# A change to a kernel

A Trainium2 kernel in raw Bass. Each change is traced through the code before it is run; then its result is given, and at the end why.

## The inputs

The reference program's inputs, by name, type and shape:

~~~text
x: float32 [4, 1024, 1024]
ctx_2048: float32 [4, 1024, 1024]
L0_xattn_w: float32 [1024]
L0_xattn_u: float32 [1024]
L0_ffn_router_w: float32 [8, 1024]
L0_ffn_w1: float32 [8, 1024, 256]
L0_ffn_w2: float32 [8, 256, 1024]
L0_ffn_w3: float32 [8, 1024, 256]
~~~

## The kernel

This version passes the check below. Parts that the changes do not touch are left out, as marked.

~~~python
from contextlib import ExitStack
import concourse.bass as bass
from concourse import mybir
ALU = mybir.AluOpType
ACT = mybir.ActivationFunctionType
AX_X = mybir.AxisListType.X
F32 = mybir.dt.float32
BF16 = mybir.dt.bfloat16
I32 = mybir.dt.int32
U32 = mybir.dt.uint32
P = 128
EPS = 1e-5
U_CAP = 50.0
DMA = 16
class Signal:
    def __init__(self, handle):
        self.handle, self.count = handle, 0
class Streams:
    def __init__(self, engines):
        self.lists = {e: [] for e in engines}
        self.passed = {}
    def put(self, engine, instruction, signal=None, by=1):
        self.lists[engine].append((instruction, signal, by))
        if signal is None:
            return None
        signal.count += by
        return signal, signal.count
    def wait(self, engine, *marks):
        for mark in marks:
            if mark is None:
                continue
            signal, value = mark
            if self.passed.get((engine, signal), 0) < value:
                self.passed[engine, signal] = value
                self.lists[engine].append((None, signal, value))
    def emit(self, name, engine):
        for instruction, signal, number in self.lists[name]:
            if instruction is None:
                engine.wait_ge(signal.handle, number)
                continue
            made = instruction(engine)
            if signal is not None:
                made.then_inc(signal.handle, number)
def wkv_moe(nc, x, ctx, decay, bonus, router, w1, w2, w3, out):
    B, T, D = x.shape
    E, _, FF = w1.shape
    TOPK = 2
    TOKENS = B * T
    UNIT = 512
    UT = UNIT // P
    UNITS = TOKENS // UNIT
    PER_ROW = T // UNIT
    J = D // P
    GROUPS = 2
    GT = TOKENS // GROUPS
    GTILES = GT // P
    GUNITS = UNITS // GROUPS
    KT = GT * TOPK // P + E - 1
    REGION = GT // P + 1
    GREG = E * REGION
    FC = FF // P
# ... lines 62 to 65 left out
    sorted_x = nc.dram_tensor("sorted_x", [GROUPS * GREG * P, D], BF16, kind="Internal").ap()
    expert_y = [nc.dram_tensor(f"expert_y{g}", [KT * P, D], BF16, kind="Internal").ap() for g in range(GROUPS)]
    residual = nc.dram_tensor("residual", [TOKENS, D], F32, kind="Internal").ap()
    with ExitStack() as stack:
        def sb(name, shape, dt):
            return stack.enter_context(nc.sbuf_tensor(name, shape, dt))
        def sig(name):
            return Signal(stack.enter_context(nc.semaphore(name)))
        w13_sb = sb("w13_sb", [P, E * J * 2 * FF], BF16)
        w2_sb = sb("w2_sb", [P, E * FC * D], BF16)
        XUNITS, NSLOTS = 3, 6
        XSLOTS = XUNITS * UT
# ... lines 78 to 80 left out
        ND = 3
# ... lines 82 to 87 left out
        LATE = UT * D * 2 // (J * 2 * FF)
        x_third = w13_sb[:, (E - LATE) * J * 2 * FF:].bitcast(F32).rearrange("p (i d) -> p i d", i=UT)
        assert UNITS % XUNITS == XUNITS - 1
        def x_unit(u):
            k = u % XUNITS
            return x_third if k == XUNITS - 1 else x_sb[:, k * UT:(k + 1) * UT, :]
        def x_tile(t):
            return x_unit(t // UT)[:, t % UT, :]
        ident = sb("ident", [P, P], F32)
        zero_b = sb("zero_b", [P, D], BF16)
# ... lines 98 to 136 left out
        TAB = GTILES * (1 + TOPK) + 4 * E + KT * (4 + 2 * E)
        tab = sb("tab", [P, TAB], F32)
        XS, YB, PICKS = 8, 4, NSLOTS // TOPK
# ... lines 140 to 150 left out
        CB = len(res_slots)
        bank = [stack.enter_context(nc.psum_tensor(f"bank{i}", [P, 512], F32)) for i in range(8)]
        ps_e, ps_b, ps_x, ps_v, ps_score, ps_small = bank[0], bank[1], bank[2:4], bank[4:6], bank[6], bank[7]
        s_const, s_setup_dma, s_setup_pe, s_setup_dve, s_setup_act = map(
            sig, ("s_const", "s_setup_dma", "s_setup_pe", "s_setup_dve", "s_setup_act"))
        s_x = [sig(f"s_x_in{i}") for i in range(XSLOTS)]
        s_v = [sig(f"s_v_in{i}") for i in range(2 * UT)]
        s_spill = [sig(f"s_spill{i}") for i in range(2)]
        s_stats, s_norm1, s_nmr1, s_exp, s_ev, s_ev_dve = map(
            sig, ("s_stats", "s_norm1", "s_nmr1", "s_exp", "s_ev", "s_ev_dve"))
        s_te, s_tv, s_tx, s_router, s_back = map(sig, ("s_te", "s_tv", "s_tx", "s_router", "s_back"))
        s_scan, s_den, s_num, s_log, s_inv, s_y, s_x1t, s_x1 = map(
            sig, ("s_scan", "s_den", "s_num", "s_log", "s_inv", "s_y", "s_x1t", "s_x1"))
        s_sum_xy, s_x1t_act = sig("s_sum_xy"), sig("s_x1t_act")
        s_route, s_norm2, s_nmr2, s_soft, s_weight, s_xn, s_rank = map(
            sig, ("s_route", "s_norm2", "s_nmr2", "s_soft", "s_weight", "s_xn", "s_rank"))
        s_scatter = [sig(f"s_scatter{i}") for i in range(NSLOTS)]
        s_pad, s_w13 = sig("s_pad"), sig("s_w13")
        s_w2 = sig("s_w2")
        s_table, s_total = sig("s_table"), sig("s_total")
        s_xs = [sig(f"s_xs{i}") for i in range(XS)]
        s_h, s_silu, s_gate, s_ht, s_htc, s_yp, s_ya, s_yd = map(
            sig, ("s_h", "s_silu", "s_gate", "s_ht", "s_htc", "s_yp", "s_ya", "s_yd"))
        s_yout = [sig(f"s_yout{i}") for i in range(YB)]
# ... lines 175 to 178 left out
        S = Streams(("sync", "gpsimd", "scalar", "vector", "tensor"))
        put, wait = S.put, S.wait
        def diagonal(tile, compare, fill):
            made = put("gpsimd", lambda g: g.memset(tile[:, :], 1.0 - fill), s_const)
            wait("gpsimd", made)
            return put("gpsimd", lambda g: g.affine_select(
                out=tile[:, :], in_=tile[:, :], compare_op=compare, fill=fill, base=0,
                pattern=[[-1, P]], channel_multiplier=1), s_const)
# ... lines 187 to 249 left out
        def load_w13(e, part):
            w = (w1, w3)[part]
            return put("gpsimd", lambda g: g.dma_start(
                w13[:, e, :, part * FF:(part + 1) * FF], w[e].rearrange("(c p) f -> p c f", p=P)), s_w13, DMA)
        def load_w2(e):
            return put("gpsimd", lambda g, e=e: g.dma_start(
                w2v[:, e, :, :], w2[e].rearrange("(c p) d -> p c d", p=P)), s_w2, DMA)
        x_in, v_in, stat, nrm, nmr, e_in, ev_in = {}, {}, {}, {}, {}, {}, {}
        te, tv, tx, den, num, inv, ym, x1t, x1m, routed_pe = {}, {}, {}, {}, {}, {}, {}, {}, {}, {}
        carried, scanned, added, spilled, squared, xn_m, scattered, copied_scores, route = (
            {}, {}, {}, {}, {}, {}, {}, {}, {})
        TENSOR_ADDS = (0, 1, 2, 3, 4, 5)
        N = UNITS * J
        def load_x(t):
            wait("sync", spilled.get(t // UT - XUNITS), xn_m.get(t - XSLOTS))
            x_in[t] = put("sync", lambda s: s.dma_start(x_tile(t), x_rows[t * P:(t + 1) * P, :]),
                          s_x[t % XSLOTS], DMA)
        def load_ctx(t):
            u, i = divmod(t, UT)
            wait("sync", tv.get((u - 2) * J + J - 1))
            v_in[t] = put("sync", lambda s: s.dma_start(ek_all[u % 2][:, 1, i, :], ctx_rows[t * P:(t + 1) * P, :]),
                          s_v[t % (2 * UT)], DMA)
        def first_norm(t):
            k = t % XSLOTS
            wait("vector", x_in[t], nmr.get(t - XSLOTS), nrm.get(t - XSLOTS))
            for h in range(2):
                mark = put("vector", lambda v, h=h: v.bn_stats(stats[:, t % 2, 6 * h:6 * h + 6],
                                                               x_tile(t)[:, h * 512:(h + 1) * 512]), s_stats)
            wait("vector", mark)
            stat[t] = put("vector", lambda v: v.bn_aggr(mv[:, k, :], stats[:, t % 2, :]), s_stats)
        def first_std(t):
            k = t % XSLOTS
            wait("scalar", stat[t], const, nmr.get(t - XSLOTS))
            mark = put("scalar", lambda a: a.activation(norm1[:, k, 0:1], mv[:, k, 1:2], ACT.Ln,
                                                        bias=eps_sb[:, 0:1]), s_norm1)
            wait("scalar", mark)
            nrm[t] = put("scalar", lambda a: a.activation(norm1[:, k, 1:2], norm1[:, k, 0:1], ACT.Exp,
                                                          scale=-0.5), s_norm1)
            wait("gpsimd", nrm[t], e_in.get((t - XSLOTS, 1)))
            nmr[t] = put("gpsimd", lambda g: g.tensor_scalar(norm1[:, k, 2:3], mv[:, k, 0:1], norm1[:, k, 1:2],
                                                             -1.0, ALU.mult, ALU.mult), s_nmr1)
        def half(h):
            return slice(h * D // 2, (h + 1) * D // 2)
        def exponential(t, h):
            u, i, k = t // UT, t % UT, t % XSLOTS
            wait("scalar", nmr[t], tv.get((u - 2) * J + J - 1))
            e_in[t, h] = put("scalar", lambda a: a.activation(
                ek_all[u % 2][:, 0, i, half(h)], x_tile(t)[:, half(h)], ACT.Exp,
                bias=norm1[:, k, 2:3], scale=norm1[:, k, 1:2]), s_exp)
        def weigh_ctx(t, h, engine="gpsimd", signal=s_ev):
            u, i = divmod(t, UT)
            wait(engine, e_in[t, h], v_in[t])
            buf = ek_all[u % 2]
            ev_in[t, h] = put(engine, lambda g: g.tensor_tensor(
                buf[:, 1, i, half(h)], buf[:, 0, i, half(h)], buf[:, 1, i, half(h)], ALU.mult), signal)
        def turn(n):
            u, j = divmod(n, J)
            buf = ek_all[u % 2]
            for part, (dst, marks, free, done, s) in enumerate((
                    (ps_e, e_in, den.get(n - 1), te, s_te), (ps_v[n % 2], ev_in, num.get(n - 2), tv, s_tv))):
                wait("tensor", const, free)
                if j % (J // 2) == 0:
                    wait("tensor", *(marks[u * UT + i, j // (J // 2)] for i in range(UT)))
                for i in range(UT):
                    done[n] = put("tensor", lambda t, i=i, dst=dst, part=part: t.transpose(
                        dst[:, i * P:(i + 1) * P], buf[:, part, i, j * P:(j + 1) * P], ident[:, :]),
                        s if i == UT - 1 else None)
        def turn_x(n):
            u, j = divmod(n, J)
            wait("tensor", x1t.get(n - 2))
            for i in range(UT):
                tx[n] = put("tensor", lambda t, i=i: t.matmul(
                    ps_x[n % 2][:, i * P:(i + 1) * P], x_unit(u)[:, i, j * P:(j + 1) * P], ident[:, :],
                    is_transpose=True, start=(i == 0), stop=(i == UT - 1 and not on_tensor(n)),
                    skip_group_check=True), s_tx if i == UT - 1 else None)
        def scan_exp(n):
            if (n // J) % PER_ROW:
                carried[n] = put("vector", lambda v: v.tensor_copy(
                    scan_sb[:, n % 2, :, 0:1], state[:, n % J, :].unsqueeze(2)), s_scan)
            scan(n, 0, ps_e, te[n])
        def scan(n, part, src, turned_m):
            j, first = n % J, (n // J) % PER_ROW == 0
            sums = scan_sb[:, n % 2, part, :]
            wait("vector", turned_m, carried.get(n))
            if first:
                put("vector", lambda v: v.tensor_copy(sums[:, 0:1], src[:, 0:1]), s_scan)
            scanned[n, part] = put("vector", lambda v: v.tensor_tensor_scan(
                out=sums[:, 1:UNIT + 1], data0=decay_k[:, j:j + 1].to_broadcast([P, UNIT]), data1=src[:, :],
                initial=0.0 if first else sums[:, 0:1], op0=ALU.mult, op1=ALU.add), s_scan)
        def add_bonus(n, part, src, dst, signal):
            j = n % J
            wait("vector", scanned[n, part])
            return put("vector", lambda v: v.scalar_tensor_tensor(
                out=dst[:, n % ND, :], in0=src[:, :], scalar=bonus_k[:, j:j + 1],
                in1=scan_sb[:, n % 2, part, 0:UNIT], op0=ALU.mult, op1=ALU.add), signal)
        def make_den(n):
            scan(n, 1, ps_v[n % 2], tv[n])
            wait("vector", ym.get(n - ND))
            den[n] = add_bonus(n, 0, ps_e, den_sb, s_den)
        def make_num(n):
            wait("vector", added.get(n - ND))
            num[n] = add_bonus(n, 1, ps_v[n % 2], num_sb, s_num)
            if (n // J) % PER_ROW < PER_ROW - 1:
                put("vector", lambda v: v.tensor_copy(
                    state[:, n % J, :].unsqueeze(2), scan_sb[:, n % 2, :, UNIT:UNIT + 1]), s_scan)
        def divide(n):
            j = n % J
            wait("scalar", den[n])
            mark = put("scalar", lambda a: a.activation(den_sb[:, n % ND, :], den_sb[:, n % ND, :], ACT.Ln,
                                                        scale=scale_k[:, j:j + 1]), s_log)
            wait("scalar", mark)
            inv[n] = put("scalar", lambda a: a.activation(den_sb[:, n % ND, :], den_sb[:, n % ND, :], ACT.Exp,
                                                          bias=shift_k[:, j:j + 1], scale=-1.0), s_inv)
        def quotient(n):
            wait("gpsimd", inv[n], num[n])
            ym[n] = put("gpsimd", lambda g: g.tensor_tensor(num_sb[:, n % ND, :], num_sb[:, n % ND, :],
                                                            den_sb[:, n % ND, :], ALU.mult), s_y)
        def on_tensor(n):
            return (n + 2) % J in TENSOR_ADDS
        def add_residual(n):
            wait("vector", tx[n], ym[n], routed_pe.get(n - 2), router_summed, summed)
            x1t[n] = added[n] = put("vector", lambda v: v.tensor_tensor(
                x1t_sb[:, n % 2, :], ps_x[n % 2][:, :], num_sb[:, n % ND, :], ALU.add), s_x1t)
        def accumulate(n):
            wait("tensor", ym[n])
            added[n] = put("tensor", lambda t: t.matmul(
                ps_x[n % 2][:, :], ident[:, :], num_sb[:, n % ND, :], start=False, stop=True,
                skip_group_check=True), s_sum_xy)
        def keep_sum(n):
            wait("scalar", added[n], routed_pe.get(n - 2), summed)
            x1t[n] = put("scalar", lambda a: a.activation(x1t_sb[:, n % 2, :], ps_x[n % 2][:, :], ACT.Copy),
                         s_x1t_act)
        def turn_back(n):
            u, j = divmod(n, J)
            wait("tensor", x1t[n], x1m.get(n - 1))
            if j == 0:
                wait("tensor", copied_scores.get(u - 1))
            for i in range(UT):
                put("tensor", lambda t, i=i: t.matmul(
                    ps_score[:, i * R1:(i + 1) * R1], x1t_sb[:, n % 2, i * P:(i + 1) * P],
                    router_t[:, j, :], start=(j == 0 and i == 0), stop=(j == J - 1), skip_group_check=True))
            for i in range(UT):
                routed_pe[n] = put("tensor", lambda t, i=i: t.transpose(
                    ps_b[:, i * P:(i + 1) * P], x1t_sb[:, n % 2, i * P:(i + 1) * P], ident[:, :]),
                    s_back if i == UT - 1 else None)
        def keep_x1(n):
            u, j = divmod(n, J)
            wait("scalar", routed_pe[n])
            x1m[n] = put("scalar", lambda a: a.activation(
                x_unit(u)[:, :, j * P:(j + 1) * P],
                ps_b[:, :].rearrange("p (i c) -> p i c", i=UT), ACT.Copy), s_x1)
        def spill(u):
            wait("sync", x1m[u * J + J - 1])
            spilled[u] = put("sync", lambda s: s.dma_start(
                residual[u * UNIT:(u + 1) * UNIT, :].rearrange("(i p) d -> p i d", p=P), x_unit(u)),
                s_spill[u % 2], DMA)
        def second_mean(u):
            wait("vector", routed_pe[u * J + J - 1], xn_m.get((u - 1) * UT + UT - 1))
            copied_scores[u] = put("vector", lambda v: v.tensor_copy(
                sc_sb[:, :, :], ps_score[:, 0:UT * R1].rearrange("p (i e) -> p i e", i=UT)), s_route)
            wait("vector", copied_scores[u])
            route["mean", u] = put("vector", lambda v: v.tensor_scalar(negmean[:, :], sc_sb[:, :, E], -1.0 / D,
                                                                       None, ALU.mult), s_route)
        def square(t):
            u, i = divmod(t, UT)
            wait("scalar", x1m[u * J + J - 1], route["mean", u], scattered.get(t - NSLOTS))
            squared[t] = put("scalar", lambda a: a.activation(
                xn_sb[:, t % NSLOTS, :], x_tile(t), ACT.Square, bias=negmean[:, i:i + 1],
                accum_out=sumsq[:, i:i + 1]), s_norm2)
        def second_std(u):
            wait("scalar", squared[u * UT + UT - 1], route.get(("soft", u - 1)))
            if u == UNITS - 1:
                put("scalar", lambda a: a.preload_act_table_set("natural_log_exp_and_others"))
            mark = put("scalar", lambda a: a.activation(norm2[:, 0, :], sumsq[:, :], ACT.Ln, scale=1.0 / D,
                                                        bias=eps_sb[:, 0:1]), s_norm2)
            wait("scalar", mark)
            route["std", u] = put("scalar", lambda a: a.activation(norm2[:, 1, :], norm2[:, 0, :], ACT.Exp,
                                                                   scale=-0.5), s_norm2)
            wait("gpsimd", route["std", u])
            route["nmr", u] = put("gpsimd", lambda g: g.tensor_tensor(norm2[:, 2, :], negmean[:, :], norm2[:, 1, :],
                                                                      ALU.mult), s_nmr2)
        def best_two(u):
            wait("vector", route["mean", u], route.get(("gap", u - 1)))
            for i in range(UT):
                mark = put("vector", lambda v, i=i: v.scalar_tensor_tensor(
                    out=score[:, i, :], in0=router_sum[:, :], scalar=negmean[:, i:i + 1],
                    in1=sc_sb[:, i, 0:E], op0=ALU.mult, op1=ALU.add), s_route)
            wait("vector", mark)
            for i in range(UT):
                mark = put("vector", lambda v, i=i: v.max(top[:, i, :], score[:, i, :]), s_route)
            wait("vector", mark)
            for i in range(UT):
                mark = put("vector", lambda v, i=i: v.max_index(top_i[:, i, :], top[:, i, :], score[:, i, :]),
                           s_route)
            route["best", u] = mark
        def choices(u):
            wait("vector", route["best", u])
            mark = put("vector", lambda v: v.tensor_copy(
                top_f[:, :, :], top_i[:, :, 0:TOPK].rearrange("p i k -> p k i")), s_route)
            wait("vector", mark)
            put("vector", lambda v: v.tensor_copy(
                expert_sb[:, u * UT:(u + 1) * UT, :], top_f[:, :, :].rearrange("p k i -> p i k")), s_route)
            for k in range(TOPK):
                mark = put("vector", lambda v, k=k: v.tensor_tensor(
                    chosen[:, k, :, :], iota_e[:, :].unsqueeze(1).to_broadcast([P, UT, E]),
                    top_f[:, k, :].unsqueeze(2).to_broadcast([P, UT, E]), ALU.is_equal), s_route)
            wait("vector", mark, route.get(("rank", u - 1)))
            mark = put("vector", lambda v: v.tensor_tensor(mask_b[:, :, :], chosen[:, 0, :, :], chosen[:, 1, :, :],
                                                           ALU.add), s_route)
            g = u % GUNITS
# ... lines 460 to 479 left out
        def normed_row(t):
            u, i = divmod(t, UT)
            wait("scalar", route["nmr", u], squared[t])
            xn_m[t] = put("scalar", lambda a: a.activation(
                xn_sb[:, t % NSLOTS, :], x_tile(t), ACT.Identity, bias=norm2[:, 2, i:i + 1],
                scale=norm2[:, 1, i:i + 1]), s_xn)
        def score_gap(u):
            wait("gpsimd", route["std", u], route["best", u])
            mark = put("gpsimd", lambda g: g.tensor_tensor(gap[:, 0, :], top[:, :, 1], top[:, :, 0], ALU.subtract),
                       s_soft)
            wait("gpsimd", mark)
            route["gap", u] = put("gpsimd", lambda g: g.tensor_tensor(gap[:, 0, :], gap[:, 0, :], norm2[:, 1, :],
                                                                      ALU.mult), s_soft)
# ... lines 493 to 522 left out
        def scatter(t, k):
            wait("gpsimd", route["rows", t // UT], xn_m[t])
            scattered[t] = put("gpsimd", lambda q: q.indirect_dma_start(
                out=sorted_x, out_offset=bass.IndirectOffsetOnAxis(ap=place_i[:, t, k:k + 1], axis=0),
                in_=xn_sb[:, t % NSLOTS, :], in_offset=None), s_scatter[t % NSLOTS], DMA)
        def count_group(g):
            u = (g + 1) * GUNITS - 1
            wait("tensor", route["place", u], route["mask", u])
            route["total", g] = put("tensor", lambda t: t.matmul(
                ps_small[:, 0:E], ones_b[:, :], before_cnt[:, GUNITS, :], start=True, stop=True), s_total)
        def pad_rows(g):
            wait("vector", route["total", g])
            route["counted", g] = put("vector", lambda v: v.tensor_copy(cnt_sb[:, g, :], ps_small[:, 0:E]), s_table)
            wait("vector", route["counted", g])
            mark = put("vector", lambda v: v.scalar_tensor_tensor(
                out=pad_f[:, :], in0=cnt_sb[:, g, :], scalar=float(g * GREG * P), in1=iota_p[:, :],
                op0=ALU.add, op1=ALU.add), s_table)
            wait("vector", mark)
            route["pad rows", g] = put("vector", lambda v: v.tensor_copy(pad_i[:, g, :], pad_f[:, :]), s_table)
        def pad_expert(g, e):
            wait("gpsimd", route["pad rows", g])
            route["pad", g] = put("gpsimd", lambda q: q.indirect_dma_start(
                out=sorted_x, out_offset=bass.IndirectOffsetOnAxis(ap=pad_i[:, g, e:e + 1], axis=0),
                in_=zero_b[:, :], in_offset=None), s_pad, DMA)
        def group_scattered(g):
            last = (g + 1) * GTILES
            return [scattered[t] for t in range(last - NSLOTS, last)]
        def table_steps(g):
            M = REGION - 1
            o = [0]
            def space(shape):
                size = 1
                for s in shape:
                    size *= s
                a = tab[:, o[0]:o[0] + size]
                o[0] += size
                return a.rearrange("p (a b) -> p a b", b=shape[-1]) if len(shape) > 1 else a
            C = GTILES * TOPK
            steps, tiles, upto, one, kk, past, row, exp_, used, move, shift, products = (
                space((M,)), space((E,)), space((E,)), space((E,)), space((KT,)), space((KT, E)), space((KT,)),
                space((KT,)), space((KT,)), space((E,)), space((C,)), space((KT * E,)))
            over, same, prod = (products[:, 0:n * m].rearrange("p (a b) -> p a b", b=m)
                                for n, m in ((E, M), (C, E), (KT, E)))
            assert o[0] <= TAB
            made = []
            def constants():
                wait("gpsimd", route.get(("table", g - 1)), route["counted", g])
                put("gpsimd", lambda q: q.iota(steps, pattern=[[P, M]], base=0, channel_multiplier=0,
                                               allow_small_or_imprecise_dtypes=True), s_const)
                put("gpsimd", lambda q: q.memset(one, 1.0), s_const)
                made.append(put("gpsimd", lambda q: q.iota(kk, pattern=[[1, KT]], base=0, channel_multiplier=0,
                                                           allow_small_or_imprecise_dtypes=True), s_const))
            rows_i = place_i[:, g * GTILES:(g + 1) * GTILES, :].rearrange("p t k -> p (t k)")
            group_experts = expert_sb[:, g * GTILES:(g + 1) * GTILES, :].rearrange("p t k -> p (t k)")
            arithmetic = [
                lambda v: v.tensor_tensor(over, cnt_sb[:, g, :].unsqueeze(2).to_broadcast([P, E, M]),
                                          steps.unsqueeze(1).to_broadcast([P, E, M]), ALU.is_gt),
                lambda v: v.tensor_reduce(tiles, over, AX_X, ALU.add),
                lambda v: v.tensor_tensor_scan(out=upto, data0=one, data1=tiles, initial=0.0,
                                               op0=ALU.mult, op1=ALU.add),
                lambda v: v.tensor_tensor(past, kk.unsqueeze(2).to_broadcast([P, KT, E]),
                                          upto.unsqueeze(1).to_broadcast([P, KT, E]), ALU.is_ge),
                lambda v: v.tensor_reduce(exp_, past, AX_X, ALU.add),
                lambda v: v.tensor_tensor(move, upto, tiles, ALU.subtract),
                lambda v: v.scalar_tensor_tensor(out=move, in0=move, scalar=float(P), in1=region_row[:, g, :],
                                                 op0=ALU.mult, op1=ALU.subtract),
                lambda v: v.tensor_tensor(same, group_experts.unsqueeze(2).to_broadcast([P, C, E]),
                                          iota_e[:, :].unsqueeze(1).to_broadcast([P, C, E]), ALU.is_equal),
                lambda v: v.tensor_tensor(same, same, move.unsqueeze(1).to_broadcast([P, C, E]), ALU.mult),
                lambda v: v.tensor_reduce(shift, same, AX_X, ALU.add),
                lambda v: v.tensor_scalar(tiles, tiles, -1.0, float(REGION), ALU.mult, ALU.add),
                lambda v: v.tensor_tensor(prod, past, tiles.unsqueeze(1).to_broadcast([P, KT, E]), ALU.mult),
                lambda v: v.tensor_reduce(row, prod, AX_X, ALU.add),
                lambda v: v.tensor_tensor(row, row, kk, ALU.add),
                lambda v: v.tensor_scalar(used, exp_, float(E), None, ALU.is_lt),
                lambda v: v.tensor_tensor(row, row, used, ALU.mult),
                lambda v: v.tensor_scalar(table_i[:, g, 0, :], row, float(P), float(g * GREG * P),
                                          ALU.mult, ALU.add),
                lambda v: v.tensor_scalar(table_i[:, g, 1, :], exp_, float(E - 1), None, ALU.min)]
            def step(fn):
                wait("vector", made[0])
                route["table", g] = put("vector", fn, s_table)
                wait("vector", route["table", g])
            def shift_rows():
                wait("vector", *group_scattered(g))
                route["shifted", g] = put("vector", lambda v: v.tensor_tensor(rows_i, rows_i, shift, ALU.add),
                                          s_table)
            return [constants] + [lambda fn=fn: step(fn) for fn in arithmetic] + [shift_rows]
        xs_in, hm, sm, gm, htm, htcm, ypm, yam, ydm, yout = {}, {}, {}, {}, {}, {}, {}, {}, {}, {}
        W13_E, W2_E = J * 2 * FF, FC * D
        KTS = KT * GROUPS
        AHEAD = XS - 2
        UP_BANKS, TURN_BANKS = (ps_e, ps_v[0]), (ps_v[1], ps_x[0])
        DOWN_BANKS = (ps_b, ps_x[1]), (ps_score, ps_small)
        ROUTED = 3
        def all_of(signal):
            return signal, signal.count
        def down_banks(k):
            return DOWN_BANKS[k % 2 if k >= ROUTED else 0]
        def row_of(engine, k):
            g, kk = divmod(k, KT)
            return engine.value_load(table_i[0:1, g, 0, kk:kk + 1], min_val=0,
                                     max_val=(GROUPS * GREG - 1) * P)
        def load_sorted(k):
            g = k // KT
            wait("sync", route["table", g], route["pad", g], *group_scattered(g), tv[N - 1], hm.get(k - XS))
            xs_in[k] = put("sync", lambda s: s.dma_start_transpose(
                out=xs_sb[:, k % XS, :, :], in_=sorted_x[bass.ds(row_of(s, k), P), :]), s_xs[k % XS], DMA)
        expert_of = {}
        def gate_up(k):
            g, kk = divmod(k, KT)
            wait("tensor", route["table", g], *map(all_of, (s_w13, s_w2)), xs_in[k], num[N - 1], gm.get(k - 2))
            for c in range(J):
                def go(t, c=c):
                    if c == 0:
                        expert_of[k] = t.value_load(table_i[0:1, g, 1, kk:kk + 1], min_val=0, max_val=E - 1)
                    return t.matmul(UP_BANKS[k % 2][:, :], xs_sb[:, k % XS, c, :],
                                    w13_sb[:, bass.ds(expert_of[k] * W13_E + c * 2 * FF, 2 * FF)],
                                    start=(c == 0), stop=(c == J - 1))
                hm[k] = put("tensor", go, s_h if c == J - 1 else None)
        def gate(k):
            wait("scalar", hm[k], gm.get(k - 2), added[N - 3], added[N - 2])
            sm[k] = put("scalar", lambda a: a.activation(silu_sb[:, k % 2, :], UP_BANKS[k % 2][:, 0:FF], ACT.Silu), s_silu)
            wait("vector", sm[k], htm.get(k - 2))
            gm[k] = put("vector", lambda v: v.tensor_tensor(h_sb[:, k % 2, :], silu_sb[:, k % 2, :],
                                                            UP_BANKS[k % 2][:, FF:2 * FF], ALU.mult), s_gate)
        def turn_h(k):
            wait("tensor", gm[k], htcm.get(k - 2), x1t[N - 2])
            dst = TURN_BANKS[k % 2][:, :].bitcast(BF16)
            for c in range(FC):
                htm[k] = put("tensor", lambda t, c=c: t.transpose(dst[:, c * P:(c + 1) * P],
                                                                  h_sb[:, k % 2, c * P:(c + 1) * P], ident_b[:, :]),
                             s_ht if c == FC - 1 else None)
            wait("vector", htm[k], ypm.get(k - 2))
            htcm[k] = put("vector", lambda v: v.tensor_copy(ht_sb[:, k % 2, :], dst[:, 0:FF]), s_htc)
        def down(k):
            banks, former = down_banks(k), k - 1 if k < ROUTED else k - 2
            wait("tensor", htcm[k], x1m[N - 1], x1t[N - 1], yam.get(former), ydm.get(former))
            if k == ROUTED:
                wait("tensor", route["counted", GROUPS - 1], copied_scores[UNITS - 1])
            for half in range(2):
                for c in range(FC):
                    ypm[k] = put("tensor", lambda t, half=half, c=c: t.matmul(
                        banks[half][:, :], ht_sb[:, k % 2, c * P:(c + 1) * P],
                        w2_sb[:, bass.ds(expert_of[k] * W2_E + c * D + half * 512, 512)],
                        start=(c == 0), stop=(c == FC - 1)), s_yp if c == FC - 1 else None)
            wait("scalar", ypm[k], yout.get(k - YB))
            yam[k] = put("scalar", lambda a: a.activation(y_sb[:, k % YB, 0:512], banks[0][:, :],
                                                          ACT.Copy), s_ya)
            wait("vector", ypm[k], yout.get(k - YB))
            ydm[k] = put("vector", lambda v: v.tensor_copy(y_sb[:, k % YB, 512:D], banks[1][:, :]), s_yd)
        def store_rows(k):
            wait("sync", yam[k], ydm[k])
            yout[k] = put("sync", lambda s: s.dma_start(
                expert_y[k // KT][k % KT * P:(k % KT + 1) * P, :], y_sb[:, k % YB, :]),
                          s_yout[k % YB], DMA)
        res_in, picks, sums_m, outs = {}, {}, {}, {}
        KEPT = (UNITS - 2) * UT
        def res_slot(t):
            return res_slots[t % CB] if t < KEPT else x_tile(t)
        def load_residual(t):
            if t < KEPT:
                wait("sync", num[N - 1], ym[N - 1], routed_pe[N - 1], *spilled.values(), outs.get(t - CB))
                res_in[t] = put("sync", lambda s: s.dma_start(res_slot(t), residual[t * P:(t + 1) * P, :]),
                                s_res[t % CB], DMA)
        def pick(t):
            g = t // GTILES
            wait("gpsimd", *(yout[k] for k in range((g + 1) * KT - YB, (g + 1) * KT)), sums_m.get(t - PICKS),
                 route["shifted", g])
            if t < PICKS:
                wait("gpsimd", *group_scattered(GROUPS - 1))
            for k in range(TOPK):
                picks[t] = put("gpsimd", lambda q, k=k: q.indirect_dma_start(
                    out=pick_sb[:, t % PICKS, k, :], out_offset=None, in_=expert_y[g],
                    in_offset=bass.IndirectOffsetOnAxis(ap=place_i[:, t, k:k + 1], axis=0)), s_pick[t % PICKS], DMA)
        def add_rows(t):
            wait("vector", picks[t], res_in.get(t), route["soft", t // UT])
            if t == KEPT:
                wait("vector", *(xn_m[t] for t in range(KEPT, TOKENS // P)))
            for k in range(TOPK):
                sums_m[t] = put("vector", lambda v, k=k: v.scalar_tensor_tensor(
                    out=res_slot(t), in0=pick_sb[:, t % PICKS, k, :], scalar=weight_sb[:, t, k:k + 1],
                    in1=res_slot(t), op0=ALU.mult, op1=ALU.add), s_sum)
                wait("vector", sums_m[t])
            wait("scalar", sums_m[t])
            slot = t % CB if t < KEPT else CB + t % 2
            outs[t] = put("scalar", lambda a: a.dma_start(out_rows[t * P:(t + 1) * P, :], res_slot(t)),
                          s_out[slot], DMA)
        def expert_step(m):
            if m < KTS:
                gate_up(m)
                gate(m)
            if 0 <= m - 1 < KTS:
                turn_h(m - 1)
            if 0 <= m - 2 < KTS:
                down(m - 2)
                store_rows(m - 2)
            if m + AHEAD < KTS:
                load_sorted(m + AHEAD)
        dispatched = {}
        NORMED = (7, 7, 8, 9)
        SCATTERS = {j: 1 for j in range(8, 16)}
        PADS = {j: 1 for j in range(12, 12 + E)}
        def finish(u, j):
            t0 = u * UT
            if j == 4:
                if u < UNITS - 2:
                    spill(u)
                best_two(u)
            if j == 5:
                choices(u)
            if 3 <= j < 6:
                square(t0 + j - 3)
            if j == 6:
                rank_tokens(u)
                square(t0 + 3)
                second_std(u)
                score_gap(u)
            if j == (6 if u == UNITS - 1 else 7):
                weights(u)
            for i, at in enumerate(NORMED):
                if j == at:
                    normed_row(t0 + i)
            if j == 8 and u % GUNITS == GUNITS - 1:
                count_group(u // GUNITS)
            if j == 9 and u % GUNITS == GUNITS - 1:
                pad_rows(u // GUNITS)
            if j == 7:
                places(u)
            for _ in range(SCATTERS.get(j, 0)):
                i, k = divmod(dispatched.setdefault(("scatters", u), 0), TOPK)
                scatter(t0 + i, k)
                dispatched["scatters", u] += 1
            if u % GUNITS == GUNITS - 1:
                for _ in range(PADS.get(j, 0)):
                    pad_expert(u // GUNITS, dispatched.setdefault(("pads", u), 0))
                    dispatched["pads", u] += 1
        EXPONENTIALS = (1, 2, 3, 4), (5, 6, 7, 8)
        def prepare(u, j):
            t0 = u * UT
            if j < UT:
                first_norm(t0 + j)
                first_std(t0 + j)
            for h in range(2):
                for i in range(UT):
                    if j == EXPONENTIALS[h][i]:
                        exponential(t0 + i, h)
                    if j == EXPONENTIALS[h][i] + 1:
                        weigh_ctx(t0 + i, h)
        for t in range(UT):
            load_x(t)
        for t in range(UT):
            load_ctx(t)
        for t in range(UT, 2 * UT):
            load_x(t)
        for t in range(UT, 2 * UT):
            load_ctx(t)
        for t in range(2 * UT, 3 * UT):
            load_x(t)
        for t in range(UT):
            first_norm(t)
            first_std(t)
            exponential(t, 0)
        for h in range(2):
            for t in range(UT):
                if h:
                    exponential(t, h)
                if t % 2 == 0 or h:
                    weigh_ctx(t, h)
                else:
                    weigh_ctx(t, h, "vector", s_ev_dve)
        late = [(e, part) for e in range(E - LATE) for part in range(2)]
        table = []
        last_weights = [lambda e=e: load_w2(e) for e in range(3)]
        last_weights += [lambda e=e, part=part: load_w13(e, part) for e in range(E - LATE, E) for part in range(2)]
        last_weights += [lambda e=e: load_w2(e) for e in range(3, E)]
        LATE_LOADS = (1, 2, 1, 2, 1, 2, 1, 2)
        FLUSH = 4
        for n in range(N + FLUSH):
            u, j = divmod(n, J)
            if n < N:
                turn(n)
                scan_exp(n)
            if u >= 1 and j == 3:
                second_mean(u - 1)
            if 0 <= n - 1 < N:
                quotient(n - 1)
            if 0 <= n - 2 < N:
                accumulate(n - 2) if on_tensor(n - 2) else add_residual(n - 2)
            if 0 <= n - 1 < N:
                turn_x(n - 1)
            if 0 <= n - 4 < N:
                keep_x1(n - 4)
            if 0 <= n - 3 < N:
                turn_back(n - 3)
            if n < N:
                make_den(n)
            for age in range(1, 4):
                if u >= age:
                    finish(u - age, j + (age - 1) * J)
            if u + 1 < UNITS:
                prepare(u + 1, j)
            if 1 <= u < UNITS:
                prepare(u, j + J)
            if 0 <= n - 2 < N and on_tensor(n - 2):
                keep_sum(n - 2)
            if n < N:
                make_num(n)
                divide(n)
            for i, at in enumerate(NORMED):
                v = u + 2 - at // J
                if j == at % J and 3 <= v < UNITS:
                    load_x(v * UT + i)
            if j == 1 and 2 <= u + 1 < UNITS:
                for i in range(UT):
                    load_ctx((u + 1) * UT + i)
            if late and n >= 2:
                load_w13(*late.pop(0))
            if u == UNITS - 1:
                wait("gpsimd", tv[u * J - 1])
                if j >= 2:
                    wait("gpsimd", xn_m[(UNITS - 2) * UT - 1], spilled[UNITS - 3])
                for _ in range(LATE_LOADS[j]):
                    last_weights.pop(0)()
            if n == (GUNITS + 1) * J + 2:
                table = table_steps(0)
            if table:
                table.pop(0)()
            if n == N:
                for k in range(AHEAD):
                    load_sorted(k)
            if n in (N, N + 1, N + FLUSH - 1):
                expert_step(min(n - N, 2))
        for m in range(FLUSH - 1, KTS + 3):
            for j in (2 * m - FLUSH + 2, 2 * m - FLUSH + 3):
                finish(UNITS - 2, j + J)
                finish(UNITS - 1, j)
            if m == KT // 2:
                table = table_steps(GROUPS - 1)
            if table:
                table.pop(0)()
                table.pop(0)() if table else None
            expert_step(m)
            if m == KT - 2:
                for t in range(CB):
                    load_residual(t)
            c, odd = divmod(m - KT - 3, 2)
            if c >= 0 and not odd and c < GTILES:
                pick(c)
            if c >= 1 and not odd and c - 1 < GTILES:
                add_rows(c - 1)
                load_residual(c - 1 + CB)
        for t in range(GTILES, TOKENS // P):
            pick(t)
            if t > GTILES:
                add_rows(t - 1)
                load_residual(t - 1 + CB)
        add_rows(TOKENS // P - 1)
        for s in (*s_out, *s_yout, *s_spill, *s_scatter, s_pad):
            wait("sync", (s, s.count))
        block = stack.enter_context(nc.Block())
        block.sync(lambda e: S.emit("sync", e))
        block.gpsimd(lambda e: S.emit("gpsimd", e))
        block.scalar(lambda e: S.emit("scalar", e))
        block.vector(lambda e: S.emit("vector", e))
        block.tensor(lambda e: S.emit("tensor", e))
_INS = ['x', 'ctx_2048', 'L0_xattn_w', 'L0_xattn_u', 'L0_ffn_router_w', 'L0_ffn_w1', 'L0_ffn_w2', 'L0_ffn_w3']
def kernel(**inputs):
    import numpy as _np
    import concourse.bacc as _bacc
    from concourse import mybir as _mybir
    from concourse.bass_utils import run_bass_kernel_spmd as _run
    nc = _bacc.Bacc("TRN2", target_bir_lowering=False, num_devices=1)
    arrays, args = {}, []
    for name in _INS:
        a = _np.ascontiguousarray(inputs[name])
        arrays[f"in_{name}_dram"] = a
        args.append(nc.dram_tensor(f"in_{name}_dram", a.shape, _mybir.dt.from_np(a.dtype), kind="ExternalInput").ap())
    out = nc.dram_tensor("out_0_dram", inputs['x'].shape, _mybir.dt.float32, kind="ExternalOutput").ap()
    wkv_moe(nc, *args, out)
    r = _run(nc, [arrays], core_ids=[0])
    return r.results[0]["out_0_dram"]
~~~

## The check

Each version is built for the chip and then run in the instruction-level simulator with its race detector on. The run must end, and the outputs must be finite and agree with the reference within bounds. A version can fail by a data race, a semaphore race, a deadlock, NaN or inf, wrong values, a read of memory that it has not written, or a refusal by the build. The simulator fills memory that was never written with NaN and refuses most reads of bytes that still belong to an earlier tile.

## Change 1, to the kernel above

~~~diff
--- before.py
+++ after.py
@@ -365,7 +365,7 @@
             ym[n] = put("gpsimd", lambda g: g.tensor_tensor(num_sb[:, n % ND, :], num_sb[:, n % ND, :],
                                                             den_sb[:, n % ND, :], ALU.mult), s_y)
         def on_tensor(n):
-            return (n + 2) % J in TENSOR_ADDS
+            return (n + 2) % J in TENSOR_ADDS and n < N - 2
         def add_residual(n):
             wait("vector", tx[n], ym[n], routed_pe.get(n - 2), router_summed, summed)
             x1t[n] = added[n] = put("vector", lambda v: v.tensor_tensor(
@@ -614,7 +614,7 @@
         AHEAD = XS - 2
         UP_BANKS, TURN_BANKS = (ps_e, ps_v[0]), (ps_v[1], ps_x[0])
         DOWN_BANKS = (ps_b, ps_x[1]), (ps_score, ps_small)
-        ROUTED = 3
+        ROUTED = 7
         def all_of(signal):
             return signal, signal.count
         def down_banks(k):
@@ -631,7 +631,7 @@
         expert_of = {}
         def gate_up(k):
             g, kk = divmod(k, KT)
-            wait("tensor", route["table", g], *map(all_of, (s_w13, s_w2)), xs_in[k], num[N - 1], gm.get(k - 2))
+            wait("tensor", route["table", g], all_of(s_w13), xs_in[k], num[N - 1], gm.get(k - 2))
             for c in range(J):
                 def go(t, c=c):
                     if c == 0:
@@ -657,7 +657,7 @@
             htcm[k] = put("vector", lambda v: v.tensor_copy(ht_sb[:, k % 2, :], dst[:, 0:FF]), s_htc)
         def down(k):
             banks, former = down_banks(k), k - 1 if k < ROUTED else k - 2
-            wait("tensor", htcm[k], x1m[N - 1], x1t[N - 1], yam.get(former), ydm.get(former))
+            wait("tensor", htcm[k], all_of(s_w2), x1m[N - 1], x1t[N - 1], yam.get(former), ydm.get(former))
             if k == ROUTED:
                 wait("tensor", route["counted", GROUPS - 1], copied_scores[UNITS - 1])
             for half in range(2):
@@ -796,7 +796,7 @@
         last_weights = [lambda e=e: load_w2(e) for e in range(3)]
         last_weights += [lambda e=e, part=part: load_w13(e, part) for e in range(E - LATE, E) for part in range(2)]
         last_weights += [lambda e=e: load_w2(e) for e in range(3, E)]
-        LATE_LOADS = (1, 2, 1, 2, 1, 2, 1, 2)
+        LATE_LOADS = (1, 1, 2, 2, 2, 2, 1, 1)
         FLUSH = 4
         for n in range(N + FLUSH):
             u, j = divmod(n, J)
@@ -854,9 +854,8 @@
             if n in (N, N + 1, N + FLUSH - 1):
                 expert_step(min(n - N, 2))
         for m in range(FLUSH - 1, KTS + 3):
-            for j in (2 * m - FLUSH + 2, 2 * m - FLUSH + 3):
-                finish(UNITS - 2, j + J)
-                finish(UNITS - 1, j)
+            finish(UNITS - 2, m + 1 + J)
+            finish(UNITS - 1, m + 1)
             if m == KT // 2:
                 table = table_steps(GROUPS - 1)
             if table:
~~~

### Trace

1. The diff by hunk.
   - `on_tensor` gains `and n < N - 2`. This touches the adds of turns N-2 and N-1 in `ps_x`, `num_sb` and `x1t_sb`, and the signals `s_x1t`, `s_sum_xy`, `s_x1t_act`.
   - `ROUTED` goes from 3 to 7, which touches the PSUM banks of `down`.
   - `gate_up` no longer waits for `s_w2`; `down` now does.
   - `LATE_LOADS` is rearranged, touching `w2_sb`, late `w13_sb` and `x_third`.
   - The tail loop makes one `finish` step per m instead of two.

2. Sizes. `bn_stats` takes two halves of 512, so D = 1024 and J = 8. An up bank of 512 columns holds 2·FF, which suggests FF = 256, giving LATE = 2 and FC = 2. The old `LATE_LOADS` sums to 12 = E + 2·LATE, so E = 8. With UNITS = 8 (consistent with `UNITS % 3 == 2` and two groups), N = 64, GT = 2048, KT = 32 + 7 = 39, KTS = 78.

3. `on_tensor`. Before, turn 62 gave (64)%8 = 0 and turn 63 gave 1, both on TensorE; now both take `add_residual`. Turns 60 and 61 gave 6 and 7 and were on VectorE already. At n = 64 `add_residual(62)` is emitted; at n = 65, `add_residual(63)`. `keep_sum` is guarded by the same `on_tensor(n - 2)`, and `turn_x` closes its group with `stop=(i == UT - 1 and not on_tensor(n))`, so no turn gets both adds or neither. The signal `s_x1t_act` simply ends lower.

4. Are the marks recorded before use? `add_residual(62)` needs `tx[62]` (turn_x at n = 63), `ym[62]` (quotient at n = 63) and `routed_pe[60]` (n = 63). `add_residual(63)` needs `tx[63]`, `ym[63]` and `routed_pe[61]`, all emitted at n = 64. `gate(0)` at n = 64 reads `added[N - 2]`, set earlier in that iteration. `turn_h(0)` at n = 65 reads `x1t[62]`; `down(0)` at n = 67 reads `x1t[63]`. All names exist.

5. Does the engine change break a bank hand-over? Turn 62 sits in `ps_x[0]`, now read by VectorE. `turn_h(1)` writes that bank and `turn_h` has `wait("tensor", gm[k], htcm.get(k - 2), x1t[N - 2])`; the mark is VectorE's own completion. Turn 63 sits in `ps_x[1]`, which `down` writes after `x1t[N - 1]`. `x1t_sb` slots are guarded by `routed_pe.get(n - 2)`. Both banks close, with the increment attached to the reading instruction, as the Trainium skill's PSUM page requires.

6. What of storage that might be laid over `num_sb`? The declarations are left out. Still, `added[62]` still means the read of `num_sb[62 % 3]` has finished. For turn 63, `routed_pe[63]` follows `turn_back(63)`, which waits for `x1t[63]`, so `load_residual`'s wait on `routed_pe[N - 1]` still covers that read, now VectorE's. `down` waits for the same mark.

7. Could VectorE jam? At n = 64 its queue takes `gm[0]` of `gate(0)` before `add_residual(63)` of n = 65. `gm[0]` needs `sm[0]`, then `hm[0]`, then `gate_up(0)`. Ahead of `gate_up(0)` on TensorE stand `turn_x(63)`, needing `x1t[61]`, and `turn_back(61)`, needing `x1t[61]` and `x1m[60]`; none needs turn 63's sum. More generally each wait names a mark from a dictionary already filled, so every wait points back in emission order and no cycle can form.

8. Weight waits. `gate_up` keeps `all_of(s_w13)` and reads only `w13_sb`. It is first evaluated at n = 64, after every `load_w13` was put, so the count is the final one. `down` has `all_of(s_w2)` ahead of its matmuls on `w2_sb`, also final. Each is the total of its semaphore, so early engine increments of a later DMA cannot satisfy it, which is the DMA page's warning about shared semaphores.
   Did the `s_w2` wait protect anything else in `gate_up`? Its outputs, `ps_e` and `ps_v[0]`, were read last by VectorE, and `num[N - 1]` covers those reads. `xs_in[k]` covers `xs_sb`.

9. `LATE_LOADS` = (1, 1, 2, 2, 2, 2, 1, 1) sums to 12, so the list empties exactly. Trips: j = 0 w2[0]; j = 1 w2[1]; j = 2 w2[2] and the first late w13; j = 3 two w13; j = 4 the last w13 and w2[3]; j = 5 w2[4], w2[5]; j = 6 and 7 the rest.
   Does any late w13 get in front of `if j >= 2: wait("gpsimd", xn_m[(UNITS - 2) * UT - 1], spilled[UNITS - 3])`? The first is at j = 2, after that wait. The last tenant of `x_third` is unit 5 (5 % 3 = 2), whose last normed row and spill those are. It closes.

10. Tail `finish`. The main loop gives unit 7 steps 0..3 and unit 6 steps 8..11 at n = 64..67. New m = 3 gives 4 and 12, m = 4 gives 5 and 13, and so on, so no step is skipped or repeated. Unit 6 scatters end at j = 15 (m = 6). Unit 7: `second_std` m = 5, `count_group` m = 7, `pad_rows` m = 8, scatters m = 7..14, pads j = 12..19 at m = 11..18.
    `square(30)` and `square(31)` at j = 5 and 6 wait for tiles 24 and 25, whose two scatters each were put by n = 67. Slots close.

11. Does the slower tail arrive late for its users? `table_steps(1)` begins at m = KT // 2 = 19 and needs `route["counted", 1]` from m = 8. It has 20 steps, two per m, ending at m = 28. `shift_rows` needs `scattered[26..31]`, last put at m = 14. `load_sorted(39)` is emitted at m = 33 and needs the table (m = 27 or 28), the last pad (m = 18) and the scatters (m = 14). `pick` begins at m = 42. All have margin.

12. `ROUTED = 7`. k = 0..6 use (`ps_b`, `ps_x[1]`) with former k - 1, so every reuse waits for `yam` and `ydm` of the previous user. k = 7 takes (`ps_score`, `ps_small`) for the first time, with `if k == ROUTED:` waiting for `route["counted", 1]` and `copied_scores[7]`. k = 8 takes the first pair, former 6, its last user; k = 9 has former 7. `down(7)` is emitted at m = 9, and `pad_rows(1)` at m = 8: the key exists by one trip. With ROUTED at 3, `down(3)` at m = 5 would have preceded it, so the two numbers were moved together.
    The other use of `ps_small` by `rank_tokens` is left out; it is emitted at m = 5, before the count.

13. ScalarE tables: `second_std(7)` preloads and runs Ln and Exp within the step j = 6, and `weights(7)` runs in that same step, so no Silu of `gate` falls between. The bodies of `weights` and `rank_tokens` are left out and unchanged.

14. Weighing. No fault is found. The riskiest access is `down(7)` writing `ps_small` and `ps_score` while routing of unit 7 is now slower; it is closed by `wait("tensor", route["counted", GROUPS - 1], copied_scores[UNITS - 1])`, recorded at m = 8 and n = 67. The next is VectorE's read of `ps_x` for turns 62 and 63, closed by the `x1t` waits in `turn_h` and `down`. The forecast is a pass, with remaining doubt in the left-out overlays of storage.

Verdict before the run: it passes the check (chance of passing: 90 in 100).

### Result

The version passed the check.

## Why change 1 passed

A near version failed with a data race:

~~~text
PsumBankConflict: PSUM bank conflict (core 0): PE WRITE(bank1) and the earlier Activation READ(bank1) both use PSUM bank 1, partitions 0-31, and nothing orders them: the earlier instruction is Activation instruction #494 and engine PE is only synchronized with Activation instructions through #493.
Prior Instruction I-3651 : ACT Activation wait:S[s_yout3]>=16 out=[dt.bfloat16@ek_odd_set+11264:[[16384, 128], [1, 512]]] in=[dt.float32@bank1_set:[[512, 128], [1, 512]], 0, 1, 0] func=ActivationFunctionType.Copy  update:S[s_ya]++1
[cut]
~~~

From that version to this one:

~~~diff
--- before.py
+++ after.py
@@ -615,5 +615,5 @@
         UP_BANKS, TURN_BANKS = (ps_e, ps_v[0]), (ps_v[1], ps_x[0])
         DOWN_BANKS = (ps_b, ps_x[1]), (ps_score, ps_small)
-        ROUTED = 8
+        ROUTED = 7
         def all_of(signal):
             return signal, signal.count
@@ -797,5 +797,5 @@
         last_weights += [lambda e=e, part=part: load_w13(e, part) for e in range(E - LATE, E) for part in range(2)]
         last_weights += [lambda e=e: load_w2(e) for e in range(3, E)]
-        LATE_LOADS = (2, 1, 2, 2, 2, 1, 1, 1)
+        LATE_LOADS = (1, 1, 2, 2, 2, 2, 1, 1)
         FLUSH = 4
         for n in range(N + FLUSH):
~~~

The easiest place to break is the change of bank pair in `down`. `DOWN_BANKS[k % 2 if k >= ROUTED else 0]` picks the pair, and `former = k - 1 if k < ROUTED else k - 2` picks whose reads to wait for. That rule comes from the code: k - 2 is the pair's last user only if step ROUTED takes the second pair, so ROUTED must be odd.

With 7, k = 0 to 6 use `ps_b` and `ps_x[1]`, k = 7 opens `ps_score` and `ps_small`, and k = 8 returns to `ps_b` waiting for `yam[6]` and `ydm[6]`, its last readers.

With 8 in the near version, k = 7 still uses `ps_b`, and k = 8 uses it again (8 % 2 = 0) but waits only for step 6. The message fits. bank1 is `ps_b`. The Activation copy waits for `s_yout3` at 16, which is `yout[3]`, so it is `yam[7]`. PE is synchronized through #493 while that read is #494. The writer is likely `down(8)`.

Size matters too: `pad_rows(1)` records `route["counted", 1]` at m = 8, and `down(7)` reads it at m = 9. In the near version's `LATE_LOADS`, the first late w13 still falls at j = 2, behind its wait. The skill's PSUM page makes such a pairing a hardware error on the chip; not run there.

The trace in hindsight. Step 12 decided it: "k = 8 takes the first pair, former 6, its last user" is exactly what the near version lacks. The trace did not draw out that an even ROUTED breaks this, and step 14 ranked the `ps_small` hand-over higher. Recounted: `down(7)` at m = 9, `pad_rows(1)` at m = 8, 20 table steps from m = 19 to m = 28, and 12 late loads.

Step 2 infers UNITS = 8 and FF = 256 from constants. Step 6 on storage laid over `num_sb`, step 12 on `rank_tokens` using `ps_small`, and step 13 on `weights` rest on left-out lines. The pass settles those doubts for this simulated run only.

To carry over. When the step at which a kernel goes from one PSUM bank pair to two alternating pairs is moved, run the steps on both sides of the switch and check that each wait names the last reader of that bank; here the parity of `ROUTED` decides it.
